# A change to a kernel

A Trainium2 kernel in raw Bass. Each change is traced through the code before it is run; then its result is given, and at the end why.

## The inputs

From the reference program:

~~~python
kernel_name = 'mk_hybrid_d1_jaxref_r8_7b8462'
~~~

The reference program's inputs, by name, type and shape:

~~~text
L0_attn_a_x: float32 [2, 1024, 128]
L0_attn_a_Wq: float32 [128, 1024]
L0_attn_a_Wkv: float32 [128, 128]
L0_attn_a_Wout: float32 [1024, 128]
L0_attn_a_bout: float32 [128]
L0_attn_a_rel_emb: float32 [32, 16]
L0_attn_b_qkv_w: float32 [128, 384]
L0_attn_b_qkv_b: float32 [384]
L0_attn_b_w1_write: float32 [128, 64]
L0_attn_b_w2_write: float32 [128, 64]
L0_attn_b_w1_read: float32 [128, 64]
L0_attn_b_w2_read: float32 [128, 64]
L0_attn_b_kv_geo_w: float32 [128, 256]
L0_attn_b_out_w: float32 [128, 128]
L0_attn_b_out_b: float32 [128]
L0_attn_b_kv_gate: float32 []
L0_attn_b_mem_scale: float32 [16]
L0_attn_b_decay_logits: float32 [16]
L0_ffn_router_w: float32 [128, 8]
L0_ffn_w1: float32 [8, 128, 512]
L0_ffn_b1: float32 [8, 512]
L0_ffn_w2: float32 [8, 512, 128]
L0_ffn_b2: float32 [8, 128]
~~~

## The kernel

This version passes the check below. Parts that the changes do not touch are left out, as marked.

~~~python
import numpy as np
import concourse.bass as bass
from concourse import mybir
from contextlib import ExitStack
F32 = mybir.dt.float32
F32R = mybir.dt.float32r
BF16 = mybir.dt.bfloat16
I32 = mybir.dt.int32
ALU = mybir.AluOpType
ACT = mybir.ActivationFunctionType
AX = mybir.AxisListType
P = 128
BATCH, SEQ, D = 2, 1024, 128
TOK = BATCH * SEQ
TILES = TOK // P
QT = SEQ // P
BANK = 512
BLK = BANK // P
# ... lines 19 to 24 left out
B_HEADS, B_DH = 16, 8
GRP = 4
REP = P // (GRP * B_DH)
PAIRS = 21
ROWS = 7 * B_HEADS
E, F, CAP = 8, 512, TOK // 8
FB = F // P
SLOTS = E * CAP
DW = D + 4
class Chain:
    def __init__(self, eng, sem):
        self.eng, self.sem, self.n = eng, sem, 0
# ... lines 37 to 40 left out
class Phase:
# ... lines 42 to 46 left out
    def sem(self, name):
        sem = self.ctx.enter_context(self.nc.semaphore(f"{self.name}_{name}"))
        self.used.append(sem)
        return sem
    def psum(self, name, shape):
        return self.ctx.enter_context(self.nc.psum_tensor(f"{self.name}_{name}", shape, F32))
    def sb(self, name, shape, dt=F32):
        return self.ctx.enter_context(self.nc.sbuf_tensor(f"{self.name}_{name}", shape, dt))
    def block(self):
        return self.ctx.enter_context(self.nc.Block())
    def __exit__(self, *a):
        out = self.ctx.__exit__(*a)
# ... lines 59 to 69 stand in the diff
        if beside is not None:
            beside(block)
        @block.vector
        def _(dve):
            link = Chain(dve, chain)
            nc.vector.memset(xnT[:, :, 0:1], 0.0)
            for i in range(TILES):
                ins = nc.vector.bn_stats(stats[:, i, :], X[:, i, :])
# ... lines 78 to 84 left out
            for i in range(TILES):
                nc.vector.tensor_scalar(xn[:, i, 0:D], X[:, i, :], mv[:, i, 0:1], rstd[:, i:i + 1],
                                        ALU.subtract, ALU.mult).then_inc(xn_ready, 1)
        @block.scalar
        def _(act):
            act.wait_ge(var_ready, 1)
            nc.scalar.activation(dev[:, :], var[:, :], ACT.Sqrt).then_inc(dev_ready, 1)
            for g in range(TILES // BLK):
                act.wait_ge(turned, g + 1)
                b, at = g // (QT // BLK), 1 + (g % (QT // BLK)) * BANK
                nc.scalar.activation(xnT[:, b, at:at + BANK], bank[g][:, :], ACT.Copy).then_inc(copied, 1)
        @block.tensor
        def _(pe):
            def logits(g):
                pe.wait_ge(copied, g + 1)
# ... lines 100 to 105 stand in the diff
                ins = nc.tensor.transpose(bank[i // BLK][:, j * P:(j + 1) * P], xn[:, i, 0:D], ident[:, :])
                if j == BLK - 1:
                    ins.then_inc(turned, 1)
                    if router is not None and i >= BLK:
                        logits(i // BLK - 1)
            if router is not None:
                logits(TILES // BLK - 1)
def attention_a(nc, name, xnT, wq, KH, KL, Vd, bias_near, woa, X, ident, loaded, biased, copies, beside):
    HS = 8
# ... lines 115 to 121 stand in the diff
    def tile(g):
        return g % QT
    def steps(g):
        return tile(g) + 1
# ... lines 126 to 137 stand in the diff
    def steps_at(g, j):
        return [i for i in range(steps(g)) if 1 + i * (HS - 1) // steps(g) == j]
    TICKS = [(g, j) for g in range(GROUPS + 1) for j in range(HS)] + [(GROUPS + 1, j) for j in range(4)]
    step_no, steps_before = {}, [0]
    for g in range(GROUPS):
        for i in range(steps(g)):
# ... lines 144 to 158 left out
    slot, kinds = {}, []
    for t in TICKS:
        for kind, key in in_turn(*t):
            slot[kind, key] = len(kinds)
            kinds.append((kind, key))
    with Phase(nc, name) as ph:
        score = [ph.psum(f"score{i}", [P, 2 * BANK]) for i in range(2)]
        bank = [ph.psum(f"slot{i}", [P, BANK]) for i in range(SLOTS_S)]
# ... lines 167 to 173 stand in the diff
        wide = [ph.sb(f"wide{i}", [P, BANK]) for i in range(2)]
        m_far, m_all = ph.sb("m_far", [P, HS]), ph.sb("m_all", [P, HS])
        rowsum, rinv = [ph.sb(f"rowsum{i}", [P, HS]) for i in range(2)], [ph.sb(f"rinv{i}", [P, HS]) for i in range(2)]
        first_done, qk_done, far_done, max_done, exp_done = (ph.sem(n) for n in ("first_done", "qk_done", "far_done", "max_done", "exp_done"))
        slot_filled, moved_a, moved_b = ph.sem("slot_filled"), ph.sem("moved_a"), ph.sem("moved_b")
# ... lines 179 to 182 left out
        def probs(g):
            return prob[g % 2]
# ... lines 185 to 196 left out
        def _(pe):
            def open_slot(u):
                if u >= SLOTS_S:
                    pe.wait_ge(*emptied(u - SLOTS_S))
                return bank[u % SLOTS_S]
            def queries(g):
                b, s = place(g)
                dst = open_slot(slot["q", g])
                at = 1 + tile(g) * P
                for jj in range(BLK):
                    w = (s * BLK + jj) * 2 * A_DH
                    ins = nc.tensor.matmul(dst[:, jj * P:(jj + 1) * P], wq[:, w:w + 2 * A_DH], xnT[:, b, at:at + P],
                                           start=True, stop=True)
                ins.then_inc(slot_filled, 1)
# ... lines 211 to 226 stand in the diff
                ins.then_inc(qk_done, 1)
            def turn(g, i, half):
                dst = open_slot(slot["ab"[half], (g, i)])
                if i == 0:
                    pe.wait_ge(exp_done, (g + 1) * HS)
                for jj in range(BLK):
                    ins = nc.tensor.transpose(dst[:, jj * P:(jj + 1) * P], probs(g)[:, 2 * jj + half, i * P:(i + 1) * P], ident[:, :])
                ins.then_inc(slot_filled, 1)
            def values(g, i):
                b, s = place(g)
                k = step_no[g, i]
                pe.wait_ge(moved_a, k + 1)
                pe.wait_ge(moved_b, k + 1)
                if i == 0 and g >= 1:
                    pe.wait_ge(scaled, g)
                for half in range(2):
                    ins = nc.tensor.matmul(o_ps[OWN[half], :], Vd[:, b * QT + i, OWN[half]], pts[half][k % RING][:, :],
                                           start=i == 0, stop=i == steps(g) - 1, tile_position=(0, half * A_DH))
                ins.then_inc(summed, 1)
            def spread_inverse(g):
                dst = open_slot(slot["r", g])
                pe.wait_ge(widened, g + 1)
                for jj in range(BLK):
                    ins = nc.tensor.transpose(dst[:, jj * P:(jj + 1) * P],
                                              wide[g % 2][:, jj * P:(jj + 1) * P], ident[:, :])
                ins.then_inc(slot_filled, 1)
            def project(g):
                b, s = place(g)
                dst = open_slot(slot["y", g])
# ... lines 256 to 258 left out
                for jj in range(BLK):
                    ins = nc.tensor.matmul(dst[:, 0:P], OT[g % 2][:, jj * P:(jj + 1) * P], woa[:, s * BLK + jj, :],
                                           start=jj == 0, stop=jj == BLK - 1)
                ins.then_inc(slot_filled, 1)
            pe.wait_ge(*loaded)
            for g, j in TICKS:
                if g == 0 and j == 0:
                    queries(0)
# ... lines 267 to 280 stand in the diff
                if g >= 2 and j == YAT:
                    project(g - 2)
                if g + 1 < GROUPS and j == QAT:
                    queries(g + 1)
        @block.vector
        def _(dve):
            far_no = {t: i for i, t in enumerate(t for t in range(UNITS) if near_cols(t // HS) < P * steps(t // HS))}
            two_no = {t: i for i, t in enumerate(t for t in range(UNITS) if P * steps(t // HS) > BANK)}
# ... lines 289 to 295 stand in the diff
                    dve.wait_ge(exp_done, t - HS + 1)
# ... lines 297 to 306 stand in the diff
                k, u = step_no[g, i], slot["b", (g, i)]
                dve.wait_ge(slot_filled, u + 1)
                if k >= RING:
                    dve.wait_ge(summed, k - RING + 1)
                nc.vector.tensor_copy(pts[1][k % RING][:, :], bank[u % SLOTS_S][:, :]).then_inc(moved_b, 1)
            def invert(g):
                dve.wait_ge(exp_done, (g + 1) * HS)
# ... lines 314 to 316 left out
            def scale_sums(g):
                dve.wait_ge(summed, steps_before[g + 1])
                dve.wait_ge(spread, g + 1)
                if g >= 2:
                    dve.wait_ge(slot_filled, slot["y", g - 2] + 1)
                nc.vector.tensor_tensor(OT[g % 2][:, :], o_ps[:, :], R[g % 2][:, :], ALU.mult).then_inc(scaled, 1)
            def add(g):
                b, s = place(g)
                u = slot["y", g]
# ... lines 326 to 330 left out
                x = X[:, b * QT + tile(g), :]
                nc.vector.tensor_tensor(x, x, bank[u % SLOTS_S][:, 0:P], ALU.add).then_inc(added, 1)
# ... lines 333 to 346 left out
        def _(act):
            def copy_queries(g):
                u = slot["q", g]
# ... lines 350 to 352 left out
                nc.scalar.activation(raw[g % 2][:, :], bank[u % SLOTS_S][:, :], ACT.Copy, scale=scale).then_inc(copied, 1)
            def high_queries(g, half):
                own = OWN[half]
                act.wait_ge(copied, g + 1)
                if g >= 2:
                    act.wait_ge(qk_done, (g - 1) * HS)
# ... lines 359 to 370 stand in the diff
                act.wait_ge(slot_filled, u + 1)
                if k >= RING:
                    act.wait_ge(summed, k - RING + 1)
                nc.scalar.activation(pts[0][k % RING][:, :], bank[u % SLOTS_S][:, :], ACT.Copy).then_inc(moved_a, 1)
            def spread_rows(g):
                u = slot["r", g]
# ... lines 377 to 379 left out
                nc.scalar.activation(R[g % 2][:, :], bank[u % SLOTS_S][:, :], ACT.Copy).then_inc(spread, 1)
            for g, j in TICKS:
                t = g * HS + j
# ... lines 383 to 398 left out
        beside(block)
        @block.gpsimd
        def _(pool):
            def split_queries(g):
                for half in range(2):
                    pool.wait_ge(high_done, 2 * g + half + 1)
                    q, own, other = QS[g % 2][half].rearrange("p j q -> p (j q)"), OWN[half], OWN[1 - half]
# ... lines 406 to 408 left out
            def widen(g):
                pool.wait_ge(inverted, g + 1)
                pool.wait_ge(queries_ready, 2 * min(g + 2, GROUPS))
                if g >= 2:
                    pool.wait_ge(slot_filled, slot["r", g - 2] + 1)
                nc.gpsimd.tensor_copy(wide[g % 2][:, :].rearrange("p (h d) -> p h d", h=HS),
                                      rinv[g % 2][:, :].unsqueeze(2).to_broadcast([P, HS, A_DH])).then_inc(widened, 1)
# ... lines 416 to 424 left out
def attention_b(nc, name, QS4, KS4, V9, O_all, ident, hmask, ones_r, ident_bf, later_bf, cols):
    NG = B_HEADS // GRP
    HALF = BANK // P
# ... lines 428 to 434 left out
    RING, SLOTS_S = 4, 3
# ... lines 436 to 458 left out
    slot = {}
# ... lines 460 to 467 left out
    with Phase(nc, name) as ph:
        st = ph.psum("st", [P, GRP, BANK])
        bank = [ph.psum(f"slot{i}", [P, BANK]) for i in range(SLOTS_S)]
# ... lines 471 to 474 left out
        least = [ph.sb(f"least{i}", [P, 2, GRP, QT]) for i in range(2)]
# ... lines 476 to 482 left out
        st_done, exp_done, masked = ph.sem("st_done"), ph.sem("exp_done"), ph.sem("masked")
# ... lines 484 to 497 left out
        def _(pe):
            def open_slot(u):
                if u >= SLOTS_S:
                    pe.wait_ge(slot_free, u - SLOTS_S + 1)
                return bank[u % SLOTS_S]
            def scores(m, a):
# ... lines 504 to 510 left out
                at = b * SEQ + c * BANK
# ... lines 512 to 516 left out
            def scores_t(n, pair):
                b, g = place(n)
                c, kt, lo = t_part(n)
                if n >= 1:
                    pe.wait_ge(exp_done, 2 * (n - 1) + pair + 1)
# ... lines 522 to 537 left out
            def values(n):
                b, g = place(n)
                c, kt, lo = t_part(n)
                if on_diagonal(n):
                    pe.wait_ge(masked, 2 * diag_before[n] + 2)
                else:
                    pe.wait_ge(exp_done, 2 * n + 2)
                if kt == 0 and chunks_before[n]:
                    pe.wait_ge(out_ready, chunks_before[n])
                for a in range(GRP):
                    ins = nc.tensor.matmul(pv[a * 32:a * 32 + VW, lo:], V9[:, b * QT + kt, g * GRP + a, :], probT[n % 2][:, a, lo:],
                                           start=kt == 0, stop=ends_chunk(n), tile_position=(0, a * 32))
                ins.then_inc(pv_done, 1)
# ... lines 551 to 580 left out
        def _(dve):
# ... lines 582 to 587 left out
            def finish_max(m):
# ... lines 589 to 591 left out
                dve.wait_ge(slot_free, slot["s", m, GRP - 1] + 1)
                found = least[G % 2][:, 0, :, half * HALF:(half + 1) * HALF]
                if half:
                    nc.vector.tensor_tensor(both[:, :, :], found, least[G % 2][:, 1, :, HALF:], ALU.min).then_inc(joined, 1)
# ... lines 596 to 611 left out
            def normalize(k):
# ... lines 613 to 620 left out
                at = b * QT + c * HALF
# ... lines 622 to 636 left out
        def _(act):
            def exp(n, pair):
# ... lines 639 to 643 left out
                nc.scalar.activation(probT[n % 2][:, two, lo:], st[:, two, lo:], ACT.Exp, scale=-1.0).then_inc(exp_done, 1)
            for n in range(0, STEPS + 1):
# ... lines 646 to 648 left out
                if n >= 1 and ends_chunk(n - 1):
                    i = chunks_before[n - 1]
                    act.wait_ge(pv_done, n)
                    if i >= 2:
                        act.wait_ge(slot_filled, slot["out", chunk_ends[i - 2]] + 1)
                    nc.scalar.activation(OT[i % 2][:, :], pv[:, :], ACT.Copy).then_inc(out_ready, 1)
        @block.gpsimd
        def _(pool):
            def query_alone(j):
                b, g = j // QT // NG, j // QT % NG
                at = b * SEQ + j % QT * P
                if j >= RING:
                    last = max(m for m in range((j - RING) // QT * PER, ((j - RING) // QT + 1) * PER) if tile_of(m) == j - RING)
                    pool.wait_ge(slot_filled, slot["s", last, GRP - 1] + 1)
# ... lines 663 to 665 left out
            for n in range(-LAG, STEPS):
# ... lines 667 to 670 left out
                if n >= 0 and on_diagonal(n):
                    c, kt, lo = t_part(n)
                    for pair in range(2):
                        pool.wait_ge(exp_done, 2 * n + pair + 1)
# ... lines 675 to 677 left out
def project_out(nc, name, O_all, blocks, w_out, bias, X, ident):
    with Phase(nc, name) as ph:
        pt = [ph.psum(f"pt{i}", [P, BANK]) for i in range(4)]
        y_ps = [ph.psum(f"y{i}", [P, BANK]) for i in range(2)]
        oT = [ph.sb(f"oT{i}", [P, blocks, P]) for i in range(2)]
        turned, y_done, y_used = ph.sem("turned"), ph.sem("y_done"), ph.sem("y_used")
# ... lines 684 to 689 left out
        def _(pe):
            def turn(i):
                for c in range(per):
# ... lines 693 to 698 left out
                    ins.then_inc(turned, 1)
# ... lines 700 to 711 left out
        def _(act):
            for i in range(TILES):
                if i >= 2:
                    act.wait_ge(y_done, i - 1)
                for c in range(per):
                    act.wait_ge(turned, i * per + c + 1)
# ... lines 718 to 721 left out
        def _(dve):
# ... lines 723 to 725 left out
            for i in range(TILES):
                dve.wait_ge(y_done, i + 1)
                nc.vector.tensor_tensor(X[:, i, :], X[:, i, :], y_ps[i % 2][:, 0:D], ALU.add).then_inc(y_used, 1)
def prepare_a(nc, xnT, wkv, KH, KL, Vd, beside):
    with Phase(nc, "prep_a") as ph:
# ... lines 731 to 736 left out
        def _(pe):
            for g in range(4):
                b, at = g // 2, 1 + (g % 2) * BANK
                nc.tensor.matmul(kp[g][:, :], wkv[:, 0, :], xnT[:, b, at:at + BANK],
                                 start=True, stop=True).then_inc(k_done, 1)
            for i in range(TILES):
                at = 1 + (i % QT) * P
# ... lines 744 to 761 left out
def route(nc, name, logit, consts, slot, gate, token):
    upper, ones_bf, prio, ebase, spare = consts
    with Phase(nc, name) as ph:
# ... lines 765 to 783 left out
        def _(act):
            act.wait_ge(shifted, 1)
            nc.scalar.activation(ex[:, :, :], rank[:, :, :], ACT.Exp).then_inc(exped, 1)
        @block.vector
        def _(dve):
            link = Chain(dve, chain)
            nc.vector.memset(fresh[:, :, :], 1.0)
            link(nc.vector.tensor_reduce(m1[:, :], logit[:, :, :], AX.X, ALU.max))
            nc.vector.tensor_tensor(rank[:, :, :], logit[:, :, :], wide(m1), ALU.subtract).then_inc(shifted, 1)
# ... lines 793 to 795 left out
            link(nc.vector.tensor_reduce(m2[:, :], best[:, :, :], AX.X, ALU.max))
# ... lines 797 to 800 left out
            link(nc.vector.tensor_reduce(first_row[:, :], base[:, :, :], AX.X, ALU.add))
            link(nc.vector.tensor_tensor(first_row[:, :], first_row[:, :], spare[:, :], ALU.subtract))
            dve.wait_ge(exped, 1)
            nc.vector.tensor_reduce(m3[:, :], ex[:, :, :], AX.X, ALU.max)
            link(nc.vector.tensor_reduce(m4[:, :], ex[:, :, :], AX.X, ALU.add))
            link(nc.vector.reciprocal(m5[:, :], m4[:, :]))
            nc.vector.tensor_tensor(gate[:, :], m3[:, :], m5[:, :], ALU.mult)
# ... lines 808 to 812 left out
            link(nc.vector.tensor_tensor(base[:, :, :], by_tile, total.rearrange("p (e t) -> p t e", e=E), ALU.subtract))
            link(nc.vector.tensor_tensor(base[:, :, :], base[:, :, :], count[:, :, :], ALU.add))
            link(nc.vector.tensor_tensor(base[:, :, :], base[:, :, :], mask[:, :, :], ALU.mult))
            link(nc.vector.tensor_reduce(pos[:, :], base[:, :, :], AX.X, ALU.add))
            nc.vector.tensor_scalar(keep[:, :], pos[:, :], float(CAP), None, ALU.is_le)
# ... lines 818 to 824 stand in the diff
        xeT = [ph.sb(f"xeT{i}", [P, CAP]) for i in range(RING)]
        hT = [ph.sb(f"hT{i}", [P, FB, CAP]) for i in range(RING)]
        ye = [ph.sb(f"ye{i}", [P, 2, D]) for i in range(RING)]
        back = ph.sb("back", [P, TILES, D])
        t_ps = [ph.psum(f"t{i}", [P, BANK])[:, 0:CAP] for i in range(RING)]
        h_ps = [ph.psum(f"h{i}", [P, 2, CAP]) for i in range(2 * RING)]
        y_ps = [ph.psum(f"y{i}", [P, BLK, D])[:, 0:2, :] for i in range(RING)]
        sent, turned, xeT_ready, h_done = ph.sem("sent"), ph.sem("turned"), ph.sem("xeT_ready"), ph.sem("h_done")
        relu_act, relu_dve, y_done, ye_ready = ph.sem("relu_act"), ph.sem("relu_dve"), ph.sem("y_done"), ph.sem("ye_ready")
        xe_ready = [ph.sem(f"xe_ready{e}") for e in range(E)]
        returned = [ph.sem(f"returned{i}") for i in range(RING)]
        fetched = [ph.sem(f"fetched{i}") for i in range(TILES // BLK)]
        block = ph.block()
        @block.gpsimd
        def _(pool):
            for i in range(TILES):
                pool.indirect_dma_start(out=xe_dram[:, :], out_offset=bass.IndirectOffsetOnAxis(ap=slot[:, i:i + 1], axis=0),
                                        in_=xn[:, i, :], in_offset=None).then_inc(sent, 16)
            for e in range(E):
                pool.wait_ge(ye_ready, e + 1)
                for c in range(2):
                    token = xe[:, 2 * e + c, D:D + 1].bitcast(I32)
                    pool.indirect_dma_start(out=ye_dram[:, :], out_offset=bass.IndirectOffsetOnAxis(ap=token, axis=0),
                                            in_=ye[e % RING][:, c, :], in_offset=None).then_inc(returned[e % RING], 16)
        @block.sync
        def _(sp):
            sp.wait_ge(sent, 16 * TILES)
            for e in range(E):
                sp.dma_start(xe[:, 2 * e:2 * e + 2, :], bass.AP(tensor=xe_dram, offset=e * (CAP * DW),
                                                                ap=[[DW, P], [P * DW, 2], [1, DW]])).then_inc(xe_ready[e], 16)
            for i in range(RING):
                sp.wait_ge(returned[i], 32 * (E // RING))
            for i in range(TILES // BLK):
                sp.dma_start(back[:, i * BLK:(i + 1) * BLK, :], bass.AP(tensor=ye_dram, offset=i * (BLK * P * D),
                                                                       ap=[[D, P], [P * D, BLK], [1, D]])).then_inc(fetched[i], 16)
        @block.tensor
        def _(pe):
            def turn(e):
                pe.wait_ge(xe_ready[e], 16)
                if e >= RING:
                    pe.wait_ge(xeT_ready, e - RING + 1)
                for c in range(2):
                    ins = nc.tensor.transpose(t_ps[e % RING][:, c * P:(c + 1) * P], xe[:, 2 * e + c, 0:D], ident[:, :])
                ins.then_inc(turned, 1)
            def first(e):
                pe.wait_ge(xeT_ready, e + 1)
                pe.wait_ge(weights[e], 48)
# ... lines 872 to 874 left out
                for f in range(FB):
                    ins = nc.tensor.matmul(h_ps[2 * (e % RING) + f // 2][:, f % 2, :], w1[:, e, f * P:(f + 1) * P], xeT[e % RING][:, :],
                                           start=True, stop=True)
                    if f % 2:
                        ins.then_inc(h_done, 1)
            def second(e):
                pe.wait_ge(relu_act, e + 1)
                pe.wait_ge(relu_dve, e + 1)
                if e >= RING:
                    pe.wait_ge(ye_ready, e - RING + 1)
                for c in range(2):
                    for f in range(FB):
# ... lines 887 to 892 stand in the diff
            for e in range(E):
                if e + 1 < E:
                    first(e + 1)
                if e + 2 < E:
# ... lines 897 to 899 left out
        def _(act):
            def copy(e):
                act.wait_ge(turned, e + 1)
                if e >= RING:
                    act.wait_ge(h_done, 2 * (e - RING) + 2)
                nc.scalar.activation(xeT[e % RING][:, :], t_ps[e % RING][:, :], ACT.Copy).then_inc(xeT_ready, 1)
            def relu(e):
                act.wait_ge(h_done, 2 * e + 1)
                if e >= RING:
                    act.wait_ge(y_done, e - RING + 1)
                for f in range(2):
                    ins = nc.scalar.activation(hT[e % RING][:, f, :], h_ps[2 * (e % RING)][:, f, :], ACT.Relu, bias=b1T[:, f, e:e + 1])
# ... lines 912 to 921 left out
        def _(dve):
            def relu(e):
                dve.wait_ge(h_done, 2 * e + 2)
                if e >= RING:
                    dve.wait_ge(y_done, e - RING + 1)
                for f in range(2, FB):
                    ins = nc.vector.tensor_scalar(hT[e % RING][:, f, :], h_ps[2 * (e % RING) + 1][:, f % 2, :],
                                                  b1T[:, f, e:e + 1], 0.0, ALU.add, ALU.max)
                ins.then_inc(relu_dve, 1)
            relu(0)
            for e in range(E):
# ... lines 933 to 936 left out
                    dve.wait_ge(returned[e % RING], 32 * (e // RING))
                nc.vector.tensor_tensor(ye[e % RING][:, :, :], y_ps[e % RING][:, :, :],
                                        b2[:, e, :].unsqueeze(1).to_broadcast([P, 2, D]), ALU.add).then_inc(ye_ready, 1)
            for i in range(TILES):
# ... lines 941 to 947 stand in the diff
    with Phase(nc, "geo") as ph:
        G_W, T_W = BATCH * 2 * QT * 8 * H, WT * 6 * H
        shared = ph.sb("shared", [P, G_W + 2 * T_W])
        G = shared[:, 0:G_W].rearrange("p (b w t a c h) -> p b w t a c h", b=BATCH, w=2, t=QT, a=2, c=4)
        T1, T2 = (shared[:, G_W + i * T_W:G_W + (i + 1) * T_W].rearrange("p (n c h) -> p n c h", n=WT, c=6) for i in range(2))
        M = [shared[0:ROWS, i * (SEQ + 1):(i + 1) * (SEQ + 1)] for i in range(2)]
        RM = [shared[0:ROWS, 2 * (SEQ + 1) + i * SEQ:2 * (SEQ + 1) + (i + 1) * SEQ] for i in range(3)]
# ... lines 955 to 962 left out
        bank = [ph.psum(f"bank{i}", [P, BANK]) for i in range(NB)]
        acc, flip = ph.psum("acc", [P, BANK]), ph.psum("flip", [P, BATCH, BLK, 64])
# ... lines 965 to 967 left out
        turned, used = ph.sem("turned"), ph.sem("used")
# ... lines 969 to 977 left out
        def _(pool):
            constants()
            pool.wait_ge(made, 2 * BATCH)
            for k in range(QK):
                g, t = k // 4, k % 4
                dst = QS4[:, g, t * BANK:(t + 1) * BANK]
# ... lines 984 to 986 left out
        def _(pe):
            def project(u):
# ... lines 989 to 991 left out
                if u < QT // 2:
                    w = u // 2
                    for j in range(4):
                        at, o = (4 * (u % 2) + j) * P, j * 8 * H
# ... lines 996 to 1000 left out
                else:
                    for j in range(2):
                        at, o = (2 * (u - QT // 2) + j) * P, j * 16 * H
# ... lines 1004 to 1006 left out
            def queries(k):
# ... lines 1008 to 1012 left out
                nc.tensor.matmul(bank[(QT + k) % NB][:, :], w_q[:, g, :], xnT[:, t // 2, 1 + (t % 2) * BANK:1 + (t % 2 + 1) * BANK],
                                 start=True, stop=True).then_inc(q_done, 1)
            def score(j):
                b, g = j // 3, j % 3
                pe.wait_ge(used, 4 * j + 4)
                for c in range(2):
                    s = (2 * b + c) * 32
                    ins = nc.tensor.matmul(acc[s:s + 32, :], sel[0:ROWS, g, :], RM[j % 3][:, c * BANK:(c + 1) * BANK],
                                           start=g == 0, stop=g == 2, tile_position=(0, s))
                ins.then_inc(scored, 1)
            def turn_scores(b):
                pe.wait_ge(s_moved, b + 1)
                rows = slice(64 * b, 64 * b + 64)
                for j in range(BLK):
                    ins = nc.tensor.transpose(flip[:, b, j, :], turned_s[rows, j * P:(j + 1) * P], ident[rows, rows])
# ... lines 1028 to 1032 left out
            for n, (b, g, w, c) in enumerate(order):
# ... lines 1034 to 1039 left out
                for j in range(BLK):
                    ins = nc.tensor.transpose(bank[n % NB][0:ROWS, j * P:(j + 1) * P],
                                              prod[w][:, b * QT + c * BLK + j, 7 * g:7 * g + 7, :].rearrange("p a h -> p (a h)"),
                                              ident[:, :])
                ins.then_inc(turned, 1)
                if n >= 9 and n % 4 == 1:
                    score((n - 9) // 4)
                if n == 19:
# ... lines 1048 to 1054 stand in the diff
                act.wait_ge(g_done, u + 1)
                if u < QT // 2:
                    w, t = u // 2, 4 * (u % 2)
                    dst = G[:, 0, w, t:t + 4, :, :, :].rearrange("p t a c h -> p (t a c h)")
                    src = bank[u % NB][:, :]
                else:
                    t = 2 * (u - QT // 2)
                    dst = G[:, 1, :, t:t + 2, :, :, :].rearrange("p w t a c h -> p t w (a c h)")
                    src = bank[u % NB][:, :].rearrange("p (t w k) -> p t w k", t=2, w=2)
                nc.scalar.activation(dst, src, ACT.Copy).then_inc(g_moved, 1)
            def queries(k):
                act.wait_ge(q_done, k + 1)
                g, t = k // 4, k % 4
                src = bank[(QT + k) % NB][:, :]
                nc.scalar.activation(QS4[:, g, t * BANK:(t + 1) * BANK], src, ACT.Identity, bias=shift_hi[:, g:g + 1],
                                     scale=q_scale[:, 0:1]).then_inc(q_ready, 1)
                nc.scalar.activation(q_rest[:, g, t * BANK:(t + 1) * BANK], src, ACT.Identity, bias=shift_lo[:, g:g + 1],
                                     scale=q_scale[:, 1:2]).then_inc(q_ready, 1)
# ... lines 1073 to 1082 left out
            def gate_exp(b):
                rows = slice(b * QT, (b + 1) * QT)
                act.wait_ge(nz, b + 1)
                nc.scalar.activation(e1[:, rows, :], z[:, rows, :], ACT.Exp, scale=-1.0).then_inc(ez, 1)
# ... lines 1087 to 1090 left out
            nc.scalar.activation(dec_e[0:ROWS, :], decay_logits[0:ROWS, :], ACT.Exp, scale=-1.0).then_inc(dec_exp, 1)
# ... lines 1092 to 1111 left out
        def _(dve):
# ... lines 1113 to 1167 left out
            def scan(b, g):
                j = b * 3 + g
                n, m = 4 * j, M[j % 2]
                for c in range(2):
                    dve.wait_ge(turned, n + c + 1)
# ... lines 1173 to 1178 left out
                for c in range(2):
                    dve.wait_ge(turned, n + c + 3)
# ... lines 1181 to 1193 left out
            nc.vector.tensor_scalar(shift_hi[:, :], q_bias[:, :], q_scale[:, 0:1], None, ALU.mult).then_inc(shifted, 1)
            nc.vector.tensor_scalar(shift_lo[:, :], q_bias[:, :], q_scale[:, 1:2], None, ALU.mult).then_inc(shifted, 1)
# ... lines 1196 to 1223 left out
def prepare_b(nc, xnT, w_kv, kv_bias, gate, KS4, V9, ident):
    H = B_HEADS
    NG = H // GRP
    NB = 3
    with Phase(nc, "prep_b") as ph:
# ... lines 1229 to 1243 left out
        def _(pe):
# ... lines 1245 to 1252 left out
            for i in range(TILES + 3):
                if i < TILES:
                    at, b = 1 + (i % QT) * P, i // QT
# ... lines 1256 to 1274 left out
        def _(dve):
# ... lines 1276 to 1282 left out
            for i in range(TILES + 2):
                if i < TILES:
                    dve.wait_ge(kv_done, i + 1)
                    nc.vector.tensor_tensor(geo[i % NB][:, :, :, :], kv_ps[i % NB][:, 2:4, :, :],
                                            gate[:, i, :].unsqueeze(1).unsqueeze(3).to_broadcast([P, 2, H, B_DH]), ALU.mult).then_inc(gated, 1)
# ... lines 1288 to 1298 left out
COLS, at = {}, 0
# ... lines 1300 to 1303 left out
TABLE_W = at
def tables():
# ... lines 1306 to 1319 left out
    sel = np.zeros((ROWS, 3, 32))
# ... lines 1321 to 1335 left out
        which = n
# ... lines 1337 to 1342 left out
def build(nc, t, out):
    ctx = ExitStack()
    with ctx:
        def sb(name, shape, dt=F32):
            return ctx.enter_context(nc.sbuf_tensor(name, shape, dt))
        def dram(name, shape):
            return nc.dram_tensor(name, shape, F32, kind="Internal")
        X, xn, xnT = sb("X", [P, TILES, D]), sb("xn", [P, TILES, DW]), sb("xnT", [P, BATCH, SEQ + 1])
        tab = sb("tab", [P, TABLE_W])
        col = {k: tab[:, lo:hi] for k, (lo, hi) in COLS.items()}
        ident = col["ident"]
# ... lines 1354 to 1356 left out
        router, b1T = sb("router", [P, E]), sb("b1T", [P, FB, E])
        w_geo, qkvw, geow = sb("w_geo", [P, 4, 4 * B_HEADS]), sb("qkvw", [P, 3 * D]), sb("geow", [P, 2 * D])
        w_kv, w_q = sb("w_kv", [P, BANK]), sb("w_q", [P, B_HEADS // GRP, P])
        kv_bias, q_bias = sb("kv_bias", [P, 2 * D]), sb("q_bias", [P, B_HEADS // GRP])
        wob, boutb = sb("wob", [P, 1, D]), sb("boutb", [P, D])
        kv_gate, scale_row, decay = sb("kv_gate", [P, 1]), sb("scale_row", [P, B_HEADS]), sb("decay", [P, 1])
        slot, gate = sb("slot", [P, TILES], I32), sb("gate", [P, TILES])
        bias_dram = dram("bias_by_query_and_key", [A_HEADS * P, BIAS_W])
        by_dist_dram = dram("bias_by_distance", [B_HEADS, BIAS_M])
        xe_dram, ye_dram = ([dram(f"{n}{k}", [SLOTS + TOK, w]) for k in range(2)] for n, w in (("to_experts", DW), ("from_experts", D)))
# ... lines 1367 to 1373 left out
        ph = attn.enter_context(Phase(nc, "setup"))
# ... lines 1375 to 1385 left out
        def _(sp):
            sp.dma_start(X[:, :, :], t["x"].rearrange("b (t p) d -> p (b t) d", p=P)).then_inc(loaded, 16)
            sp.dma_start(tab[:, :], t["table"]).then_inc(loaded, 16)
            sp.dma_start(rel[0:BUCKETS, :], t["rel_emb"]).then_inc(loaded, 16)
# ... lines 1390 to 1392 left out
            sp.wait_ge(loaded, 16 * 5)
        @block.tensor
        def _(pe):
# ... lines 1396 to 1398 left out
            nc.tensor.matmul(g_ps[0:A_HEADS, 0:BIAS_M], rel[:, :], tab[0:BUCKETS + 1, lo:hi], start=True, stop=True).then_inc(g_done, 1)
# ... lines 1400 to 1410 left out
        def fills(block):
            @block.sync
            def _(sp):
                sp.wait_ge(g_ready, 1)
                sp.dma_start(by_dist_dram[:, :], g_sb[:, :]).then_inc(g_stored, 16)
                sp.wait_ge(g_stored, 16)
                sp.dma_start(wqa[:, :], t["Wq"]).then_inc(tables_ready, 16)
# ... lines 1418 to 1422 left out
        def bias_stored(block):
            @block.sync
            def _(sp):
                for i in range(2):
                    heads = slice(i * A_HEADS // 2, (i + 1) * A_HEADS // 2)
                    sp.wait_ge(expanded[i], 16)
                    sp.dma_start(bias_near[:, heads, BANK - BIAS_W:], bias_dram[:, :].rearrange("(h p) w -> p h w", p=P)[:, heads, :]).then_inc(tables_ready, 16)
                for dst, src in (
                    [(woa[:, :, :], t["Wout"].rearrange("(j p) d -> p j d", p=P)), (bouta[:, :], row(t["bout"], D)),
                     (router[:, :], t["router_w"]), (qkvw[:, :], t["qkv_w"]), (geow[:, :], t["kv_geo_w"]),
                     (kv_bias[:, :], row(t["qkv_b"], 2 * D, D)), (wob[:, 0, :], t["out_w"]), (boutb[:, :], row(t["out_b"], D)),
                     (kv_gate[:, :], bass.AP(tensor=t["kv_gate"].tensor, offset=0, ap=[[0, P], [1, 1]])),
                     (scale_row[:, :], row(t["mem_scale"], B_HEADS))]
                    + [(w_geo[:, i, :], t[k]) for i, k in enumerate(("w1_write", "w1_read", "w2_write", "w2_read"))]
                ):
                    sp.dma_start(dst, src).then_inc(late, 16)
        def last_loads(block):
            @block.sync
            def _(sp):
                for h in range(ROWS // B_HEADS):
                    sp.dma_start(decay[h * B_HEADS:(h + 1) * B_HEADS, :], t["decay_logits"].rearrange("(h a) -> h a", a=1)).then_inc(small, 16)
                for a in range(GRP):
                    for r in range(REP):
                        sp.dma_start(q_bias[a * 32 + r * B_DH:a * 32 + (r + 1) * B_DH, :],
                                      bass.AP(tensor=t["qkv_b"].tensor, offset=a * B_DH, ap=[[1, B_DH], [GRP * B_DH, B_HEADS // GRP]]), allow_slow_non_contiguous=True
                                      ).then_inc(small, 16)
                for f in range(FB):
                    sp.dma_start(b1T[:, f, :], t["b1"][:, f * P:(f + 1) * P].rearrange("e p -> p e"), allow_slow_non_contiguous=True).then_inc(small, 16)
                sp.wait_ge(cleared, 1)
                for k in range(2):
                    sp.dma_start(bass.AP(tensor=xe_dram[k], offset=0, ap=[[DW, P], [P * DW, TILES], [1, DW]]), xn[:, :, :]).then_inc(zfill, 16)
                    sp.dma_start(bass.AP(tensor=ye_dram[k], offset=0, ap=[[D, P], [P * D, TILES], [1, D]]), xn[:, :, 0:D]).then_inc(zfill, 16)
                sp.wait_ge(zfill, 64)
                sp.wait_ge(late, 16 * LATE)
                sp.wait_ge(small, 16 * (ROWS // B_HEADS + GRP * REP + FB))
        def copies(pool):
            nc.gpsimd.memset(xn[:, :, 0:D], 0.0).then_inc(cleared, 1)
            pool.wait_ge(late, 16 * LATE)
            nc.gpsimd.tensor_tensor(X[:, :, :], X[:, :, :], bouta[:, :].unsqueeze(1).to_broadcast([P, TILES, D]),
                                    ALU.add).then_inc(biased, 1)
            nc.gpsimd.tensor_copy(w_kv[:, 0:2 * D], qkvw[:, D:]).then_inc(cleared, 1)
            nc.gpsimd.tensor_copy(w_kv[:, 2 * D:], geow[:, :]).then_inc(cleared, 1)
            nc.gpsimd.tensor_copy(w_q[:, :, :].rearrange("p g (a r d) -> p (g a) r d", a=GRP, r=REP),
                                  qkvw[:, 0:D].rearrange("p (h d) -> p h d", h=B_HEADS).unsqueeze(2).to_broadcast([P, B_HEADS, REP, B_DH])).then_inc(cleared, 1)
            pool.wait_ge(cleared, 4)
            w_lines = geow[:, :].rearrange("p (w a c h) -> p w a c h", w=2, a=2, c=4)
            for i in range(4):
                nc.gpsimd.tensor_copy(w_lines[:, i % 2, i // 2, :, :].rearrange("p c h -> p h c"),
# ... lines 1471 to 1477 stand in the diff
                w1, w2, b2 = w.sb("w1", [P, E, F]), w.sb("w2", [P, E, FB, D]), w.sb("b2", [P, E, D])
                weights = [w.sem(f"expert{e}") for e in range(E)]
                def loads(block):
                    @block.sync
                    def _(sp):
                        for e in range(E):
                            sp.dma_start(w1[:, e, :], t["w1"][e]).then_inc(weights[e], 16)
                            sp.dma_start(w2[:, e, :, :], t["w2"][e].rearrange("(f p) d -> p f d", p=P)).then_inc(weights[e], 16)
# ... lines 1486 to 1500 stand in the diff
            ident_bf, later_bf = (a.enter_context(nc.sbuf_tensor(n, [P, P], BF16)) for n in ("ident_bf", "later_bf"))
            cols = [a.enter_context(nc.sbuf_tensor(f"cols{i}", [P, QT, P], F32)) for i in range(2)]
            QS4 = a.enter_context(nc.sbuf_tensor("QS4", [P, B_HEADS // GRP, TOK], F32R))
            def constants():
                nc.gpsimd.tensor_copy(ones_r[:, :], col["ones"])
                nc.gpsimd.tensor_copy(ident_bf[:, :], ident[:, :])
                nc.gpsimd.tensor_copy(later_bf[:, :], col["window"])
# ... lines 1508 to 1514 stand in the diff
            O = a.enter_context(nc.sbuf_tensor("Ob", [P, TILES, D], F32))
            attention_b(nc, "attn_b", QS4, KS4, V9, O, ident, col["hmask"], ones_r, ident_bf, later_bf, cols)
            project_out(nc, "out_b", O, 1, wob, boutb, X, ident)
        moe("moe2", 1)
        with Phase(nc, "store") as ph:
# ... lines 1520 to 1522 left out
            def _(sp):
                sp.dma_start(out.rearrange("b (t p) d -> p (b t) d", p=P), X[:, :, :]).then_inc(stored, 16)
                sp.wait_ge(stored, 16)
def kernel(**inputs):
# ... lines 1527 to 1538 left out
    out = nc.dram_tensor("out_0_dram", (BATCH, SEQ, D), F32, kind="ExternalOutput").ap()
# ... lines 1540 to 1542 left out
~~~

## The check

Each version is built for the chip and then run in the instruction-level simulator with its race detector on. The run must end, and the outputs must be finite and agree with the reference within bounds. A version can fail by a data race, a semaphore race, a deadlock, NaN or inf, wrong values, a read of memory that it has not written, or a refusal by the build. The simulator fills memory that was never written with NaN and refuses most reads of bytes that still belong to an earlier tile.

## Change 1, to the kernel above

~~~diff
--- before.py
+++ after.py
@@ -59,11 +59,12 @@
         for sem in self.used:
             self.nc.sync.sem_clear(sem)
         return out
-def layernorm(nc, name, X, xn, xnT, ident, router=None, logit=None, beside=None):
+def layernorm(nc, name, X, xn, xnT, ident, filler, router=None, logit=None, beside=None):
     with Phase(nc, name) as ph:
         stats, mv = ph.sb("stats", [P, TILES, 6]), ph.sb("mv", [P, TILES, 2])
         var, dev, rstd = ph.sb("var", [P, TILES]), ph.sb("dev", [P, TILES]), ph.sb("rstd", [P, TILES])
         bank = [ph.psum(f"bank{i}", [P, BANK]) for i in range(TILES // BLK)]
+        unread = ph.psum("unread", [P, BANK])
         chain, var_ready, dev_ready = ph.sem("chain"), ph.sem("var_ready"), ph.sem("dev_ready")
         xn_ready, turned, copied = ph.sem("xn_ready"), ph.sem("turned"), ph.sem("copied")
         block = ph.block()
@@ -100,6 +101,8 @@
                 for i in range(g * BLK, (g + 1) * BLK):
                     at = 1 + (i % QT) * P
                     nc.tensor.matmul(logit[:, i, :], xnT[:, i // QT, at:at + P], router[:, :], start=True, stop=True)
+            for i in range(3):
+                nc.tensor.matmul(unread[:, :], ident[:, :], filler, start=True, stop=True)
             for i in range(TILES):
                 pe.wait_ge(xn_ready, i + 1)
                 j = i % BLK
@@ -115,7 +118,7 @@
     SETS = BATCH * A_HEADS // HS
     GROUPS = SETS * QT
     UNITS = GROUPS * HS
-    RING, SLOTS_S = 4, 3
+    RING, SLOTS_S = 3, 3
     QAT, RAT, YAT = 2, 5, 3
     scale = -(A_DH ** -0.5)
     OWN = [slice(0, A_DH), slice(A_DH, P)]
@@ -126,12 +129,6 @@
     def place(g):
         n = g // QT
         return n // 2, n % 2
-    def is_long(t):
-        return steps(t // HS) > BLK
-    def first_col(t):
-        return 0 if is_long(t) else t // 2 % 2 * BANK
-    def used_before(t):
-        return t - 2 if is_long(t) or t < 4 or is_long(t - 2) else t - 4
     def near_cols(g):
         n = P * steps(g)
         return n - BANK if n - BANK >= BIAS_W else min(n, BIAS_W)
@@ -167,7 +164,7 @@
         o_ps = ph.psum("o", [P, BANK])
         QS = [[ph.sb(f"QS{i}{c}", [P, BLK, P], F32R) for c in "ab"] for i in range(2)]
         raw = [ph.sb(f"raw{i}", [P, BANK]) for i in range(2)]
-        prob = [ph.sb(f"prob{i}", [P, HS, SEQ - P * (1 - i)]) for i in range(2)]
+        prob = [ph.sb(f"prob{i}", [P, HS, SEQ]) for i in range(2)]
         pts = [[ph.sb(f"pts{c}{i}", [P, BANK]) for i in range(RING)] for c in "ab"]
         R = [ph.sb(f"R{i}", [P, BANK]) for i in range(2)]
         OT = [ph.sb(f"OT{i}", [P, BANK]) for i in range(2)]
@@ -211,16 +208,15 @@
             def scores(g, j):
                 b, s = place(g)
                 qt, t = tile(g), g * HS + j
-                at_col = first_col(t)
-                if used_before(t) >= 0 and (t >= 4 or is_long(t)):
-                    pe.wait_ge(exp_done, used_before(t) + 1)
+                if t >= 2:
+                    pe.wait_ge(exp_done, t - 1)
                 if j == 0:
                     pe.wait_ge(queries_ready, 2 * (g + 1))
                 for c0 in range(0, P * (qt + 1), BANK):
                     w = max(min(BANK, P * (qt + 1) - c0), 2 * P)
                     at = b * SEQ + c0
                     for k, part in enumerate((KH, KL)):
-                        ins = nc.tensor.matmul(score[t % 2][:, at_col + c0:at_col + c0 + w], QS[g % 2][j % 2][:, j // 2, :],
+                        ins = nc.tensor.matmul(score[t % 2][:, c0:c0 + w], QS[g % 2][j % 2][:, j // 2, :],
                                                part[:, at:at + w], start=k == 0, stop=k == 1)
                     if k == 1 and c0 + BANK < P * (qt + 1):
                         ins.then_inc(first_done, 1)
@@ -267,14 +263,12 @@
                 if g < GROUPS:
                     scores(g, j)
                 if j == 0 and g >= 2:
-                    for i in range((steps(g - 2) - 1) // 2 * 2, steps(g - 2)):
-                        values(g - 2, i)
+                    values(g - 2, steps(g - 2) - 1)
                 if 0 < g <= GROUPS:
                     for i in steps_at(g - 1, j):
                         turn(g - 1, i, 0)
                         turn(g - 1, i, 1)
-                        if i > 0 and i % 2 == 0:
-                            values(g - 1, i - 2)
+                        if i > 0:
                             values(g - 1, i - 1)
                     if j == RAT:
                         spread_inverse(g - 1)
@@ -289,7 +283,6 @@
             def row_max(g, j):
                 b, s = place(g)
                 t, nk = g * HS + j, P * steps(g)
-                at = first_col(t)
                 win = near_cols(g)
                 least = 3e38
                 if t >= HS:
@@ -297,10 +290,10 @@
                 dve.wait_ge(*((first_done, two_no[t] + 1) if nk - win == BANK else (qk_done, t + 1)))
                 if nk > win:
                     least = m_far[:, j:j + 1]
-                    nc.vector.tensor_reduce(least, score[t % 2][:, at:at + nk - win], AX.X, ALU.min).then_inc(far_done, 1)
+                    nc.vector.tensor_reduce(least, score[t % 2][:, 0:nk - win], AX.X, ALU.min).then_inc(far_done, 1)
                     dve.wait_ge(far_done, far_no[t] + 1)
                     dve.wait_ge(qk_done, t + 1)
-                near = score[t % 2][:, at + nk - win:at + nk]
+                near = score[t % 2][:, nk - win:nk]
                 nc.vector.tensor_tensor_reduce(out=near, in0=near, in1=bias_near[:, s * HS + j, BANK - win:], scale=1.0, scalar=least,
                                                op0=ALU.add, op1=ALU.min, accum_out=m_all[:, j:j + 1]).then_inc(max_done, 1)
             def move(g, i):
@@ -359,12 +352,12 @@
                 nc.scalar.activation(QS[g % 2][half].rearrange("p j q -> p (j q)")[own, :], raw[g % 2][own, :], ACT.Copy).then_inc(high_done, 1)
             def exp(t):
                 g, j = t // HS, t % HS
-                nk, at = P * steps(g), first_col(t)
+                nk = P * steps(g)
                 act.wait_ge(max_done, t + 1)
                 if j == 0 and g >= 2:
                     act.wait_ge(slot_filled, slot["b", (g - 2, steps(g - 2) - 1)] + 1)
                     act.wait_ge(inverted, g - 1)
-                nc.scalar.activation(probs(g)[:, j, 0:nk], score[t % 2][:, at:at + nk], ACT.Exp, bias=m_all[:, j:j + 1], scale=-1.0,
+                nc.scalar.activation(probs(g)[:, j, 0:nk], score[t % 2][:, 0:nk], ACT.Exp, bias=m_all[:, j:j + 1], scale=-1.0,
                                      accum_out=rowsum[g % 2][:, j:j + 1]).then_inc(exp_done, 1)
             def move(g, i):
                 k, u = step_no[g, i], slot["a", (g, i)]
@@ -818,7 +811,7 @@
             link(nc.vector.tensor_tensor(row[:, :], first_row[:, :], pos[:, :], ALU.add))
             link(nc.vector.tensor_tensor(row[:, :], row[:, :], keep[:, :], ALU.mult))
             nc.vector.scalar_tensor_tensor(slot[:, :], row[:, :], -1.0, spare[:, :], ALU.add, ALU.add)
-def experts(nc, name, xn, X, slot, gate, b1T, w1, w2, b2, weights, xe_dram, ye_dram, ident):
+def experts(nc, name, xn, X, slot, gate, b1T, w1, w2, b2, weights, xe_dram, ye_dram, ident, filler):
     with Phase(nc, name) as ph:
         RING = 2
         xe = ph.sb("xe", [P, SLOTS // P, DW])
@@ -887,6 +880,10 @@
                         ins = nc.tensor.matmul(y_ps[e % RING][:, c, :], hT[e % RING][:, f, c * P:(c + 1) * P], w2[:, e, f, :],
                                                start=f == 0, stop=f == FB - 1)
                 ins.then_inc(y_done, 1)
+            pe.wait_ge(sent, 16 * (TILES - 3))
+            for i in range(5):
+                nc.tensor.matmul(y_ps[0].rearrange("p c d -> p (c d)"), ident[:, :], filler[:, 0:2 * D], start=True, stop=True)
+                nc.tensor.matmul(y_ps[1].rearrange("p c d -> p (c d)"), ident[:, :], filler[:, 0:2 * D], start=True, stop=True)
             turn(0)
             turn(1)
             first(0)
@@ -941,7 +938,7 @@
                 if i % BLK == 0:
                     dve.wait_ge(fetched[i // BLK], 16)
                 nc.vector.scalar_tensor_tensor(X[:, i, :], back[:, i, :], gate[:, i:i + 1], X[:, i, :], ALU.mult, ALU.add)
-def geometry(nc, xnT, w_geo, sel, decay_logits, scale_row, kv_gate, gate, ident, constants, w_q, q_bias, q_scale, QS4):
+def geometry(nc, xnT, w_geo, sel, decay_logits, scale_row, kv_gate, gate, ident, constants, w_q, q_bias, q_scale, QS4, filler):
     H = B_HEADS
     WT = 2 * QT
     NB = 6
@@ -1048,7 +1045,10 @@
                     turn_scores(0)
             score(4)
             score(5)
+            nc.tensor.matmul(bank[0][:, :], ident[:, :], filler, start=True, stop=True)
             turn_scores(1)
+            for i in range(3):
+                nc.tensor.matmul(bank[1 + i][:, :], ident[:, :], filler, start=True, stop=True)
         @block.scalar
         def _(act):
             def moved(u):
@@ -1471,7 +1471,7 @@
                                       w_geo[:, i, :].rearrange("p (h c) -> p h c", c=4)).then_inc(cleared, 1)
             pool.wait_ge(cleared, 8)
             pool.wait_ge(biased, 1)
-        layernorm(nc, "a_ln", X, xn, xnT, ident, beside=fills)
+        layernorm(nc, "a_ln", X, xn, xnT, ident, tab[:, 0:BANK], beside=fills)
         prepare_a(nc, xnT, wkv[:, :, :, :].rearrange("p a b d -> p a (b d)"), KH, KL, Vd, bias_stored)
         def moe(name, k):
             with Phase(nc, name + "_weights") as w:
@@ -1486,15 +1486,15 @@
                             sp.dma_start(b2[:, e, :], row(t["b2"], D, e * D)).then_inc(weights[e], 16)
                 with nc.psum_tensor(name + "_logit", [P, BANK // E, E], F32) as banked:
                     logit = banked[:, 0:TILES, :]
-                    layernorm(nc, name + "_ln", X, xn, xnT, ident, router, logit, loads)
+                    layernorm(nc, name + "_ln", X, xn, xnT, ident, tab[:, 0:BANK], router, logit, loads)
                     route(nc, name + "_route", logit,
                           (upper_bf, ones_bf) + tuple(col[k].rearrange("p (t e) -> p t e", t=TILES) for k in ("prio", "ebase"))
                           + (col["spare"],), slot, gate, xn[:, :, D].bitcast(I32))
-                experts(nc, name + "_experts", xn, X, slot, gate, b1T, w1, w2, b2, weights, xe_dram[k], ye_dram[k], ident)
+                experts(nc, name + "_experts", xn, X, slot, gate, b1T, w1, w2, b2, weights, xe_dram[k], ye_dram[k], ident, tab[:, 0:BANK])
         with attn:
             attention_a(nc, "attn_a", xnT, wqa, KH, KL, Vd, bias_near, woa, X, ident, (tables_ready, 16 * 3), biased, copies, last_loads)
         moe("moe1", 0)
-        layernorm(nc, "b_ln", X, xn, xnT, ident)
+        layernorm(nc, "b_ln", X, xn, xnT, ident, tab[:, 0:BANK])
         with ExitStack() as a:
             gate_b = a.enter_context(nc.sbuf_tensor("gate_b", [P, TILES, B_HEADS], F32))
             ones_r = a.enter_context(nc.sbuf_tensor("ones_r", [P, P], F32R))
@@ -1508,7 +1508,7 @@
                 for c in cols:
                     nc.gpsimd.memset(c[:, :, :], 0.0)
             geometry(nc, xnT, geow[:, :], col["sel"].rearrange("p (g h) -> p g h", g=3), decay, scale_row, kv_gate, gate_b, ident,
-                     constants, w_q, q_bias, col["qscale"], QS4)
+                     constants, w_q, q_bias, col["qscale"], QS4, tab[:, 0:BANK])
             KS4 = a.enter_context(nc.sbuf_tensor("KS4", [P, B_HEADS // GRP, TOK], F32R))
             V9 = a.enter_context(nc.sbuf_tensor("V9", [P, TILES, B_HEADS, 32], F32))
             prepare_b(nc, xnT, w_kv, kv_bias, gate_b, KS4, V9, ident)
~~~

### Trace

1. The hunks, in order.
- `layernorm`: new parameter `filler`, PSUM tensor `unread` [P, 512] F32 (one bank), three PE matmuls into it before the transposes.
- `attention_a`: `RING` 4 to 3 (`pts`, `moved_a`, `moved_b`, `summed`).
- `is_long`, `first_col` and `used_before` removed.
- `prob[0]` widened from 896 to 1024 columns.
- `scores`: always column 0 of `score[t % 2]`, wait `exp_done >= t - 1` from t = 2.
- PE tick loop: `values` one step behind `turn`, instead of in pairs.
- `row_max` and `exp`: column offset dropped.
- `experts`: `filler`, a PE wait on `sent`, ten matmuls into `y_ps[0]` and `y_ps[1]`.
- `geometry`: one matmul into `bank[0]` after `score(5)`, three into `bank[1..3]` at the end.
- Call sites pass `tab[:, 0:BANK]`.

2. Space. In SBUF `prob[0]` grows by 8 * 128 * 4 = 4096 bytes per partition; one fewer ring entry in each half frees 2 * 512 * 4 = 4096. The net is zero. In PSUM `layernorm` has TILES // BLK = 4 banks plus `unread` = 5, and the router logit makes 6 of 8. `attention_a` keeps 4 + 3 + 1 = 8.

3. Filler operands. `ident` and `tab[:, 0:BANK]` are F32 in SBUF, K = 128, M = 128, N = 512: one bank of output. `tab` is written by `sp.dma_start(tab[:, :], t["table"]).then_inc(loaded, 16)`, and SP later has `sp.wait_ge(loaded, 16 * 5)` in the setup block, ahead of `a_ln`. TABLE_W stands in left-out lines, but ident, prio, ebase and the all-ones and window columns are already more than 512. `unread` is never read. Its three writes are PE against PE in one bank, and the Trainium skill (TensorE page) states that matmuls start and complete in program order. No data fault here.

4. Score buffer. Can `scores(t)` overwrite a live score? t = 2 waits `exp_done >= 1`, so exp(0) has read `score[0]`; t = 9 waits 8, exp(7), the last reader of `score[1]`; t = UNITS - 1 waits UNITS - 2. `row_max(t - 2)` precedes exp(t - 2) through `max_done`. With column 0 everywhere, producer, `row_max` and exp name the same columns. At qt = 0 the width is max(128, 256) = 256, inside the first bank. The wait is the one long units used before. It closes.

5. Ring of 3. Move k waits `summed >= k - 2`, so values(k - 3) has read the slot. PE issues turn(k) and then values(k - 1), so values(k - 3) is issued before turn(k - 1). First trips: k = 0, 1, 2 have no wait; k = 3 waits for values(0), issued after turn(1). At a group's end the last step is left for tick (g, 0) by `values(g - 2, steps(g - 2) - 1)`; `steps_at` gives j >= 1, so this comes before the next group's first turn. With one step, i = 0 issues no value in the loop and the leftover line issues it. Every step is summed once and in order, matching `step_no`, `start=i == 0` and `stop`. No missing product.

6. Does the earlier `values(g, 0)` deadlock on `scaled >= g`? With 8 steps, i = 0 and i = 1 both fall in j = 1, so values(g, 0) is now issued at tick (g + 1, 1); before, it came after turn 2, at j = 2. It needs `scale_sums(g - 1)`, whose inputs are `summed` through values(g - 1, last), issued at (g + 1, 0), and `spread`, from (g, RAT). The inputs are therefore ahead of it. The DVE tick at which `scale_sums` stands is in left-out lines; at j = 0 or 1 it proceeds, after j = 1 it would stall behind a `row_max` whose scores PE has not issued. The printed lines do not decide this; it remains a small possibility.

7. `prob[0]`: even groups use at most 7 * 128 = 896 columns; 1024 covers them.

8. Geometry. The transposes end at n = 23 with NB = 6; banks 0 to 3 are last used by n = 18 to 21. `score(5)` does `pe.wait_ge(used, 4 * j + 4)` with j = 5, i.e. 24. Do all 24 `used` counts follow the reads of the banks? The increments are left out, but `score(4)` and `score(5)` need the RMs that the scan makes from those banks. So `bank[0]` is rewritten after its reader, and banks 1 to 3 later still. `acc` and `flip` are other banks. No printed reader follows these writes in the phase.

9. Experts, the data side. `y_ps[0]` is the first 2 * 128 columns of a bank, so "p c d -> p (c d)" is a contiguous 256, matched by `filler[:, 0:2 * D]`. The first real write is `second(0)`, later on the same PE queue, with `start=f == 0` overwriting. DVE reads only after `y_done`. No wrong sum and no hang: 256 increments come in all.

10. Experts, the wait: `pe.wait_ge(sent, 16 * (TILES - 3))` = 16 * 13 = 208. Which increments meet it? Pool issues 16 scatters, each `.then_inc(sent, 16)`, with no wait between any two of them. All may be in flight, and the total is 256. Is 208 met only by the first 13? The Trainium skill (DMA page) says a transfer runs over engines that finish independently, each adding its own +1, and that with two DMAs in flight on one semaphore the later one's increments can fill the earlier count. So 208 can be reached by full counts of 13 scatters, or by partial counts from all 16.

11. Does any other wait close this? SP's `sp.wait_ge(sent, 16 * TILES)` is the full 256, which only one set can meet, but it is on another engine and later. Elsewhere in the phase partial progress has its own semaphore: `xe_ready[e]`, `fetched[i]`, `weights[e]` at its whole 48. `returned[e % RING]` at 32 is safe, since the next pair on it needs a `ye_ready` issued after that wait. The new wait is the only one that stops in the middle of a stream of unordered DMA increments. The filler behind it reads no scattered data, so values are not harmed, but the wait itself is ambiguous.

12. Weighing. Buffers, operands and sums close at steps 2 to 9. The possible stall of step 6 rests on unseen lines. The `sent >= 208` wait is ambiguous on every run of the first `experts` call. The forecast is a semaphore race there, with the reservation that a detector which orders one queue's DMAs, or minds only waits that data depend on, would let it through.

Verdict before the run: it fails with a semaphore race (chance of passing: 40 in 100).

### Result

The version failed with a semaphore race.

~~~text
SemaphoreRace: PE (I-8294) waits for semaphore $158 moe1_experts_sent >= 208, which can be met by Pool (I-8172) (incremented it to 16), Pool (I-8175) (incremented it to 32), Pool (I-8178) (incremented it to 48), Pool (I-8181) (incremented it to 64), Pool (I-8184) (incremented it to 80), Pool (I-8187) (incremented it to 96), Pool (I-8190) (incremented it to 112), Pool (I-8193) (incremented it to 128), Pool (I-8196) (incremented it to 144), Pool (I-8199) (incremented it to 160), Pool (I-8202) (incremented it to 176), Pool (I-8205) (incremented it to 192), Pool (I-8208) (incremented it to 208) and also by Pool (I-8181) (incremented it to 64), Pool (I-8184) (incremented it to 80), Pool (I-8187) (incremented it to 96), Pool (I-8190) (incremented it to 112), Pool (I-8193) (incremented it to 128), Pool (I-8196) (incremented it to 144), Pool (I-8199) (incremented it to 160), Pool (I-8202) (incre
~~~

## Trying a fix

Steps 10 and 11 found it: PE (I-8294) waits for `moe1_experts_sent >= 208`, 16 * 13, while 16 unordered Pool scatters raise it to 256. Only the complete count has one meeting set, so the wait becomes `16 * TILES`, as on SP; the filler still precedes `turn(0)`.

~~~diff
--- before.py
+++ after.py
@@ -881,5 +881,5 @@
                                                start=f == 0, stop=f == FB - 1)
                 ins.then_inc(y_done, 1)
-            pe.wait_ge(sent, 16 * (TILES - 3))
+            pe.wait_ge(sent, 16 * TILES)
             for i in range(5):
                 nc.tensor.matmul(y_ps[0].rearrange("p c d -> p (c d)"), ident[:, :], filler[:, 0:2 * D], start=True, stop=True)
~~~

All 16 increments of 16 are needed for 256, so no other subset can meet the wait, in `moe1` or `moe2`. Pool issues the scatters without waiting for PE, so no cycle arises, and space is unchanged. The filler starts later but can stand beside the `xe` loads. The remaining risk is a second fault, likely only in later phases such as `geometry`, whose printed waits appear to cover its filler writes. Chance of passing: 87 in 100.

The patched version passed the check.

The pass confirms that 256 removes the ambiguous wait and that no second fault showed; it was not run on a chip. The patch cures the fault but adds more order than the filler needs: the ten matmuls read nothing scattered, yet now wait for all 16 scatters. The forecast's trust in `geometry` also rests on the left-out `used` increments. No other printed place needs mending.

## Why change 1 failed

The rule is that a wait on a semaphore shared by DMAs in flight together is sound at their full total, which one set of increments alone can meet. It comes from the message. The Trainium skill's DMA page supports it: engines finish independently, and increments of a later DMA can fill an earlier count. Before the change the one printed wait on `sent` was SP's, at the full total.

On a chip the early wake would spoil no data here: the ten filler matmuls behind it read `ident` and `filler`, `second` overwrites `y_ps` with `start=f == 0`, and `turn` waits on `xe_ready[e]`. Not run on a chip.

The trace in hindsight. Steps 10 and 11 decided it. Step 5 says "k = 3 waits for values(0), issued after turn(1)", but group 0 has one step, so values(0) is issued by the leftover line at tick (2, 0), before turn(1) at tick (2, 1); "PE issues turn(k) and then values(k - 1)" holds only inside a group. The value comes earlier than the step says, so its conclusion about the ring stands. Step 6's doubt about the tick of `scale_sums`, and steps 3 and 8, which leaned on left-out lines (TABLE_W, the `used` increments), are settled for the simulator by the patched version, which keeps all those lines. Step 12's reservation about a lenient detector is settled: it objects even though no data depends on the wait.

To carry over. When a new wait is put on a semaphore that several unordered DMAs increment, check that its value is the full total of the increments that can be in flight. A partial count is sound only where every increment it leaves out is ordered after the wait or after the increments it counts; otherwise give the counted DMAs a semaphore of their own.
